# A change to a kernel

A Trainium2 kernel in Tile for eight cores. Each change is traced through the code before it is run; then its result is given, and at the end why.

## The inputs

From the reference program:

~~~python
kernel_name = 'mk_xattn_ffn_d1_seqx_r4_3042fd'
~~~

The reference program's inputs, by name, type and shape, before any split over the cores:

~~~text
x: bfloat16 [4, 512, 512]
ctx_2048: bfloat16 [4, 512, 512]
L0_ffn_Wr: bfloat16 [512, 8]
L0_ffn_Wg: bfloat16 [8, 512, 512]
L0_ffn_Wu: bfloat16 [8, 512, 512]
L0_ffn_Wd: bfloat16 [8, 512, 512]
~~~

## The kernel

This version passes the check below.

~~~python
from concourse import mybir, bass
from concourse.libnrt import (
    TRN2_NUM_CORES_PER_NODE,
    PhysicalAddress,
    get_dma_mask_from_physical,
    logical_to_physical_core_id,
)
from concourse.masks import make_identity
F = mybir.dt.float32
B = mybir.dt.bfloat16
U32 = mybir.dt.uint32
I32 = mybir.dt.int32
A = mybir.AluOpType
AF = mybir.ActivationFunctionType
X = mybir.AxisListType.X
C1 = 52
KC = 24576.0
def core_rank(phys, node):
    return [logical_to_physical_core_id(c, node, trn_type="TRN2") for c in range(TRN2_NUM_CORES_PER_NODE)].index(phys)
def route(phys, node, rank):
    me = core_rank(phys, node)
    dst = logical_to_physical_core_id(me - me % 8 + rank, node, trn_type="TRN2")
    return PhysicalAddress.from_phys(dst), get_dma_mask_from_physical(phys, dst)
def arms_needed():
    n = TRN2_NUM_CORES_PER_NODE
    maps = [[logical_to_physical_core_id(c, node, trn_type="TRN2") for c in range(n)] for node in range(4)]
    if all(m == maps[0] for m in maps):
        return n
    return 2 * n if maps[0] == maps[2] and maps[1] == maps[3] else 4 * n
def input_shard_spec():
    return {
        "x": (("core_a", "core_b"), "hbm", None),
        "ctx_2048": (("core_a", "core_b"), "hbm", None),
    }
def kernel(tc, ins, outs):
    nc = tc.nc
    out = outs[0]
    groups = [list(range(8))]
    with tc.sbuf_pool(name="sb", bufs=1) as sb, tc.psum_pool(name="ps", bufs=2) as pp:
        every = sb.tile([128, 2, 8, 2, 256], B, name="every")
        cx = [sb.tile([128, 2, n], B, name="cx%d" % n) for n in (512, 528)]
        ident = sb.tile([128, 128], B, name="ident")
        make_identity(nc, ident[:])
        nc.vector.memset(every[:, 0, 1:8].rearrange("p b c d -> p (b c d)").bitcast(F), 0.0)
        nc.gpsimd.memset(every[:, 1, 1:8].rearrange("p b c d -> p (b c d)").bitcast(F), 0.0)
        with tc.collective(replica_groups=groups, shared_outs=[every[:], cx[0][:], cx[1][:]], sems=10) as cc:
            with tc.manual_schedule():
                program(tc, ins, out, sb, pp, cc, every, cx, ident)
def program(tc, ins, out, sb, pp, cc, every, cx, ident):
        nc = tc.nc
        V, S, G, T = nc.vector, nc.scalar, nc.gpsimd, nc.tensor
        POOL = mybir.EngineType.Pool
        def psum(tag, shape, dt=F):
            return pp.tile(shape, dt, name="p" + tag, tag=tag)
        def warm(n, tag="mm"):
            p = psum(tag, [128, 512])
            for i in range(n):
                T.matmul(p[:], zf[:, 0:128], zf[:], start=True, stop=True)
        xb = sb.tile([128, 2, 512], B, name="xb")
        cb = sb.tile([128, 2, 512], B, name="cb")
        wr = sb.tile([128, 4, 9], B, name="wr")
        wg = sb.tile([128, 8, 4, 512], B, name="wg")
        wu = sb.tile([128, 8, 4, 512], B, name="wu")
        wd = sb.tile([128, 8, 4, 512], B, name="wd")
        for n in range(2):
            nc.sync.dma_start(out=cb[:, n], in_=ins["ctx_2048"][0, n * 128:n * 128 + 128])
        nc.sync.dma_start(out=xb[:], in_=ins["x"][0].rearrange("(a p) d -> p a d", p=128))
        nc.sync.dma_start(out=wr[:, :, 0:8], in_=ins["L0_ffn_Wr"][:].rearrange("(k p) e -> p k e", p=128))
        def load_gu(e):
            a = nc.sync.dma_start(out=wg[:, e], in_=ins["L0_ffn_Wg"][e].rearrange("(k p) f -> p k f", p=128))
            nc.sync.dma_start(out=wu[:, e], in_=ins["L0_ffn_Wu"][e].rearrange("(k p) f -> p k f", p=128))
            return a
        load_gu(0)
        load_gu(1)
        S.preload_act_table(AF.Sqrt)
        eps = sb.tile([128, 1], F, name="eps")
        V.memset(eps[:], 1e-5)
        zf = sb.tile([128, 512], B, name="zf")
        V.memset(zf[:], 0.0)
        sc9 = sb.tile([128, 2, 9], F, name="sc9")
        V.memset(sc9[:], 1.0)
        ones = sb.tile([128, 128], B, name="ones")
        G.memset(ones[:], 1.0)
        G.memset(wr[:, :, 8:9], -1.0 / 512)
        um = sb.tile([128, 128], B, name="um")
        G.affine_select(um[:], ones[:], [[1, 128]], A.is_gt, 0.0, base=0, channel_multiplier=-1)
        G.affine_select(um[:], um[:], [[1, 128]], A.not_equal, -128.0, base=0, channel_multiplier=-1)
        iop = sb.tile([128, 64], F, name="iop")
        G.iota(iop[:], [[1, 64]], base=-128, channel_multiplier=0, allow_small_or_imprecise_dtypes=True)
        G.memset(iop[:, C1:64], 4096.0)
        io8 = sb.tile([128, 8], U32, name="io8")
        G.iota(io8[:], [[1, 8]], base=0, channel_multiplier=0)
        sid = sb.tile([128, 1], F, name="sid")
        for h in range(2):
            G.iota(sid[64 * h:64 * h + 64], [[0, 1]], base=-128, channel_multiplier=1, allow_small_or_imprecise_dtypes=True)
            G.affine_select(sid[64 * h:64 * h + 64], sid[64 * h:64 * h + 64], [[0, 1]], A.is_ge, 4096.0,
                            base=C1 - 1, channel_multiplier=-1)
        hT = sb.tile([128, 8, 4, 2, 64], B, name="hT")
        warm(3)
        cam = sb.tile([128, 8], B, name="cam")
        st = sb.tile([128, 2, 6], F, name="st")
        mv = sb.tile([128, 2, 2], F, name="mv")
        nm1 = sb.tile([128, 2], F, name="nm1")
        sd1 = sb.tile([128, 2], F, name="sd1")
        rs1 = sb.tile([128, 2], F, name="rs1")
        xc = sb.tile([128, 2, 512], F, name="xc")
        cmx = sb.tile([8, 1], F, name="cmx")
        cdg = sb.tile([8, 8], B, name="cdg")
        csafe = sb.tile([128, 8], F, name="csafe")
        cs1 = sb.tile([128, 8], F, name="cs1")
        own = sb.tile([128, 1040], B, name="own")
        cdq0 = own[:, 1024:1040].bitcast(F)
        csum = sb.tile([128, 8], F, name="csum")
        xT = sb.tile([128, 4, 2, 128], B, name="xT")
        cmT = psum("g", [8, 128], B)
        cbp = psum("g", [128, 8])
        csp = psum("u", [128, 8])
        pxT = psum("u", [128, 4, 2, 128], B)
        for n in range(2):
            V.tensor_reduce(cam[:, 4 * n:4 * n + 4], cb[:, n].rearrange("p (k c) -> p k c", k=4), X, A.max,
                            apply_absolute_value=True)
        T.transpose(cmT[:], cam[:], ident[:])
        for k in range(4):
            for i in range(2):
                T.transpose(pxT[:, k, i], xb[:, i, k * 128:k * 128 + 128], ident[:])
        S.copy(xT[:], pxT[:])
        V.bn_stats(st[:, 0], xb[:, 0])
        V.tensor_reduce(cmx[:], cmT[:], X, A.max)
        V.bn_aggr(mv[:, 0], st[:, 0])
        V.tensor_scalar(cdg[:], ident[0:8, 0:8], cmx[:], None, A.mult)
        T.matmul(cbp[:], ones[0:8, :], cdg[:], start=True, stop=True)
        V.tensor_scalar(nm1[:, 0:1], mv[:, 0, 0:1], -1.0, None, A.mult)
        G.tensor_scalar(xc[:, 0], xb[:, 0], nm1[:, 0:1], 1.0, A.add, A.mult)
        V.bn_stats(st[:, 1], xb[:, 1])
        V.tensor_scalar(csafe[:], cbp[:], 1e-6, None, A.max)
        V.bn_aggr(mv[:, 1], st[:, 1])
        V.reciprocal(cs1[:], csafe[:])
        V.tensor_scalar(nm1[:, 1:2], mv[:, 1, 0:1], -1.0, None, A.mult)
        G.tensor_scalar(xc[:, 1], xb[:, 1], nm1[:, 1:2], 1.0, A.add, A.mult)
        V.tensor_scalar(cs1[:], cs1[:], 448.0, None, A.mult)
        V.tensor_scalar(cdq0, csafe[:], 1.0 / 448.0, None, A.mult)
        S.activation(sd1[:], mv[:, :, 1], AF.Sqrt, bias=eps[:], scale=1.0)
        V.reciprocal(rs1[:], sd1[:])
        for k in range(4):
            T.matmul(csp[:], ones[:], wr[:, k, 0:8], start=(k == 0), stop=(k == 3))
        warm(12)
        cq = sb.tile([128, 2, 2, 2, 128], F, name="cq")
        ct = sb.tile([128, 2, 512], B, name="ct")
        cd = sb.tile([128, 2, 512], B, name="cd")
        xq = sb.tile([128, 2, 4, 128], F, name="xq")
        xt = sb.tile([128, 2, 512], B, name="xt")
        xd = sb.tile([128, 2, 512], B, name="xd")
        xr = sb.tile([128, 2, 4, 128], B, name="xr")
        xv = sb.tile([128, 2, 4, 128], B, name="xv")
        xam = sb.tile([128, 2, 4], F, name="xam")
        xsafe = sb.tile([128, 2, 4], F, name="xsafe")
        xs1 = sb.tile([128, 2, 4], F, name="xs1")
        co = [own[:, 512 * h:512 * h + 512] for h in range(2)]
        cqf = [cq[:, h].rearrange("p a b c -> p (a b c)") for h in range(2)]
        xqf = [xq[:, h].rearrange("p b c -> p (b c)") for h in range(2)]
        xrf = [xr[:, h].rearrange("p b c -> p (b c)") for h in range(2)]
        rsb = rs1[:].unsqueeze(2).broadcast_to([128, 2, 4])
        def scale_act(o, i, s):
            S.activation(o, i, AF.Copy, scale=s)
        def scale_pool(o, i, s):
            G.tensor_scalar(o, i, s, 1.0, A.mult, A.mult)
        def times17(t, q):
            G.tensor_scalar(t, q, 17.0, 1.0, A.mult, A.mult)
        def absmax(i):
            V.tensor_reduce(xam[:, i], xc[:, i].rearrange("p (k c) -> p k c", k=4), X, A.max, apply_absolute_value=True)
        def rest(d, q, t):
            V.tensor_tensor(d, q, t, A.subtract)
        def join(r, t, d):
            V.tensor_tensor(r, t, d, A.add)
        def floor_ulp(r):
            return V.tensor_scalar(r, r, KC, KC, A.add, A.subtract)
        def cquant(h):
            for n in range(2):
                for kk in range(2):
                    k = 2 * h + kk
                    scale_act(cq[:, h, n, kk], cb[:, n, k * 128:k * 128 + 128], cs1[:, n * 4 + k:n * 4 + k + 1])
        cquant(1)
        times17(ct[:, 1], cqf[1])
        cquant(0)
        times17(ct[:, 0], cqf[0])
        G.tensor_tensor(cd[:, 0], cqf[0], ct[:, 0], A.subtract)
        absmax(0)
        absmax(1)
        V.tensor_tensor(xsafe[:], xam[:], rsb, A.mult)
        V.tensor_copy(csum[:], csp[:])
        V.tensor_scalar(xsafe[:], xsafe[:], 1e-4, None, A.max)
        V.reciprocal(xs1[:], xsafe[:])
        V.scalar_tensor_tensor(xs1[:], xs1[:], 448.0, rsb, A.mult, A.mult)
        for i in range(2):
            for k in range(4):
                scale_act(xq[:, i, k], xc[:, i, k * 128:k * 128 + 128], xs1[:, i, k:k + 1])
            if i == 1:
                S.activation(xt[:, 1], xqf[1], AF.Copy, scale=17.0)
        rest(cd[:, 1], cqf[1], ct[:, 1])
        join(co[1], ct[:, 1], cd[:, 1])
        V.tensor_scalar(sc9[:, :, 0:8].rearrange("p a (k h) -> p a k h", h=2),
                        xsafe[:].unsqueeze(3).broadcast_to([128, 2, 4, 2]), 1.0 / 448.0, None, A.mult)
        floor_ulp(co[1])
        V.tensor_scalar(xt[:, 0], xqf[0], 17.0, None, A.mult)
        join(co[0], ct[:, 0], cd[:, 0])
        last_round = floor_ulp(co[0])
        parts = ((1, slice(512, 1040)), (0, slice(0, 512)))
        for arm in tc.SwitchCoreId([POOL], n=arms_needed()):
            phys = int(arm) % TRN2_NUM_CORES_PER_NODE
            rank = arm.logical % 8
            for n, part in parts:
                for to in (rank ^ 1, rank):
                    pa, mask = route(phys, arm.node_id_4, to)
                    cc.remote_dma(cx[n][:, rank % 2], own[:, part], remote_sem=cc.sems[8 + n], pid=pa.pnc,
                                  routing_id=pa.rid, dma_engine_mask=mask)
        for n, part in parts:
            cc.wait_inc(cc.sems[8 + n], 32, acquire=[cx[n][:]])
        gate = load_gu(2)
        tc.add_manual_dep(gate.ins, last_round.ins.name,
                          mybir.DependencyInfo(mybir.DependencyClass.Sync, mybir.DependencyReason.DATA),
                          reason="the swap goes first")
        for e in range(3, 8):
            load_gu(e)
        for j in range(2):
            for e in range(8):
                nc.sync.dma_start(
                    out=wd[:, e, :, j * 256:(j + 1) * 256],
                    in_=ins["L0_ffn_Wd"][e, :, j * 256:(j + 1) * 256].rearrange("(k p) f -> p k f", p=128))
        cdqk = sb.tile([128, 4, 4], F, name="cdqk")
        mw = sb.tile([128, 4, 4, 9], F, name="mw")
        ms = sb.tile([128, 4, 9], F, name="ms")
        mhl = sb.tile([128, 4, 2, 9], B, name="mhl")
        wqT = sb.tile([128, 4, 4, 128], B, name="wqT")
        xrT = sb.tile([128, 4, 2, 128], B, name="xrT")
        xvT = sb.tile([128, 4, 2, 128], B, name="xvT")
        mp = psum("g", [128, 4, 4, 9])
        KS = (2, 3, 0, 1)
        def cblk(k, n):
            at = (n % 2) * 256 + (k % 2) * 128
            return cx[k // 2][:, n // 2, at:at + 128]
        cps = {}
        def cturn(k, tag):
            cps[k] = psum(tag, [128, 4, 128], B)
            for n in range(4):
                T.transpose(cps[k][:, n], cblk(k, n), ident[:])
        def cevac(k, eng, ns=range(4)):
            if eng is V:
                V.tensor_tensor(wqT[:, k], cps[k][:], cdqk[:, k].unsqueeze(2).broadcast_to([128, 4, 128]), A.mult)
            else:
                for n in ns:
                    scale_act(wqT[:, k, n], cps[k][:, n], cdqk[:, k, n:n + 1])
        def turn(dst, src, i, tag, eng):
            p = psum(tag, [128, 4, 128], B)
            for k in range(4):
                T.transpose(p[:, k], src[:, i, k], ident[:])
            if eng is V:
                V.tensor_copy(dst[:, :, i], p[:])
            else:
                S.copy(dst[:, :, i], p[:])
        def project(k):
            for n in range(4):
                T.matmul(mp[:, k, n], cblk(k, n), wr[:, n], start=True, stop=True)
        aps = [psum("mm", [128, 512]) for i in range(2)]
        def attn(i, ks):
            for k in ks:
                T.matmul(aps[i][:], xvT[:, k, i], wqT[:, k].rearrange("p a b -> p (a b)"), start=False,
                         stop=(k == KS[3]))
        warm(3, "u")
        project(2)
        project(3)
        cturn(2, "tp")
        cturn(3, "tp")
        warm(1, "u")
        project(0)
        project(1)
        for a in range(2):
            V.tensor_copy(cdqk[:, :, 2 * a:2 * a + 2],
                          cx[1][:, a, 512:528].bitcast(F).rearrange("p (n k) -> p k n", k=4))
        rest(xd[:, 0], xqf[0], xt[:, 0])
        join(xrf[0], xt[:, 0], xd[:, 0])
        rest(xd[:, 1], xqf[1], xt[:, 1])
        floor_ulp(xrf[0])
        join(xrf[1], xt[:, 1], xd[:, 1])
        V.tensor_tensor(mw[:], mp[:], cdqk[:].unsqueeze(3).broadcast_to([128, 4, 4, 9]), A.mult)
        floor_ulp(xrf[1])
        V.tensor_reduce(ms[:], mw[:].rearrange("p k n e -> p k e n"), X, A.add)
        for i in range(2):
            for k in range(4 - i):
                scale_pool(xv[:, i, k], xr[:, i, k], sc9[:, i, 2 * k:2 * k + 1])
        cevac(2, S)
        cevac(3, S)
        for i in range(2):
            T.matmul(aps[i][:], ident[:], xb[:, i], start=True, stop=False)
        rp = psum("g", [128, 2, 9, 9])
        for i in range(2):
            for k in range(4):
                T.matmul(rp[:, i, 8], xT[:, k, i], wr[:, k], start=(k == 0), stop=(k == 3))
        turn(xrT, xr, 0, "u", S)
        scale_act(xv[:, 1, 3], xr[:, 1, 3], sc9[:, 1, 6:7])
        V.tensor_copy(mhl[:, :, 0], ms[:])
        cturn(0, "tp")
        V.tensor_tensor(mhl[:, :, 1], ms[:], mhl[:, :, 0], A.subtract)
        turn(xrT, xr, 1, "u", V)
        cturn(1, "tp")
        cevac(0, S, (0, 1))
        turn(xvT, xv, 0, "u", S)
        cevac(0, S, (2, 3))
        for i in range(2):
            for k in range(4):
                T.matmul(rp[:, i, 2 * k:2 * k + 2], xrT[:, k, i], mhl[:, k], start=True, stop=True)
        cevac(1, V)
        attn(0, KS[:1])
        turn(xvT, xv, 1, "u", S)
        attn(0, KS[1:])
        attn(1, KS[:2])
        zs = sb.tile([128, 2, 9, 9], F, name="zs")
        V.tensor_tensor(zs[:], rp[:], sc9[:].unsqueeze(3).broadcast_to([128, 2, 9, 9]), A.mult)
        raw = sb.tile([128, 2, 9], F, name="raw")
        V.tensor_reduce(raw[:], zs[:].rearrange("p a g e -> p a e g"), X, A.add)
        z = sb.tile([128, 2, 8], F, name="z")
        top = sb.tile([128, 2, 8], F, name="top")
        idx = sb.tile([128, 2, 8], U32, name="idx")
        for i in range(2):
            V.scalar_tensor_tensor(z[:, i], csum[:], raw[:, i, 8:9], raw[:, i, 0:8], A.mult, A.add)
        for i in range(2):
            V.max(top[:, i], z[:, i])
        for i in range(2):
            V.max_index(idx[:, i], top[:, i], z[:, i])
        m12 = sb.tile([128, 2, 2, 8], F, name="m12")
        V.tensor_tensor(m12[:], io8[:].unsqueeze(1).unsqueeze(1).broadcast_to([128, 2, 2, 8]),
                        idx[:, :, 0:2].rearrange("p i j -> p j i").unsqueeze(3).broadcast_to([128, 2, 2, 8]), A.is_equal)
        mk = sb.tile([128, 2, 8], B, name="mk")
        V.tensor_tensor(mk[:], m12[:, 0], m12[:, 1], A.add)
        wsl = sb.tile([128, 8], F, name="wsl")
        G.memset(wsl[:], 0.0)
        G.memset(hT[:, :, :, :, C1:64], 0.0)
        most = sb.tile([128, 1], I32, name="most")
        pos = psum("g", [128, 2, 8])
        load = psum("u", [128, 2, 8])
        T.matmul(pos[:], um[:], mk[:], start=True, stop=True)
        T.matmul(load[:], ones[:], mk[:], start=True, stop=True)
        attn(1, KS[2:])
        warm(9, "tp")
        x2 = sb.tile([128, 2, 512], F, name="x2")
        x2n = sb.tile([128, 2, 512], B, name="x2n")
        st2 = sb.tile([128, 2, 6], F, name="st2")
        mv2 = sb.tile([128, 2, 2], F, name="mv2")
        sd2 = sb.tile([128, 2], F, name="sd2")
        rs2 = sb.tile([128, 2], F, name="rs2")
        nm2 = sb.tile([128, 2], F, name="nm2")
        poss = sb.tile([128, 2, 8], F, name="poss")
        def place(pr, at):
            V.tensor_tensor(pm[:, :, 2 * pr:2 * pr + 2], iop[:, 0:C1].unsqueeze(1).unsqueeze(1).broadcast_to([128, 2, 2, C1]),
                            at[:, :, 2 * pr:2 * pr + 2].unsqueeze(3).broadcast_to([128, 2, 2, C1]), A.is_equal)
        pm = sb.tile([128, 2, 8, C1], B, name="pm")
        pt = sb.tile([128, 2, 4, 128], B, name="pt")
        V.bn_stats(st2[:, 0], aps[0][:])
        V.bn_aggr(mv2[:, 0], st2[:, 0])
        place(0, pos)
        V.bn_stats(st2[:, 1], aps[1][:])
        S.copy(x2[:, 0], aps[0][:])
        V.bn_aggr(mv2[:, 1], st2[:, 1])
        S.activation(sd2[:], mv2[:, :, 1], AF.Sqrt, bias=eps[:], scale=1.0)
        S.copy(x2[:, 1], aps[1][:])
        S.preload_act_table(AF.Silu)
        V.tensor_reduce(most[:], load[:].rearrange("p a e -> p (a e)"), X, A.max)
        V.reciprocal(rs2[:], sd2[:])
        V.scalar_tensor_tensor(nm2[:], mv2[:, :, 0], -1.0, rs2[:], A.mult, A.mult)
        def norm(eng, i, c):
            eng.tensor_scalar(x2n[:, i, c], x2[:, i, c], rs2[:, i:i + 1], nm2[:, i:i + 1], A.mult, A.add)
        norm(G, 0, slice(0, 384))
        norm(V, 0, slice(384, 512))
        norm(V, 1, slice(0, 512))
        V.tensor_copy(poss[:], pos[:])
        mrs = []
        for i in range(2):
            mr = sb.tile([128, 4, 2, 64], B, name="mr%d" % i)
            mk3 = mk[:, i].rearrange("p (a b) -> p a b", b=2)
            for h in range(2):
                G.tensor_copy(mr[:, :, h], mk3[:, :, h if i == 0 else 1 - h].unsqueeze(2).broadcast_to([128, 4, 64]))
            mrs.append(mr)
        xg = sb.tile([128, 4, 4, 4, C1], B, name="xg")
        def gather(pr):
            for h in range(2):
                gp = [psum(("tp", "mm")[i], [128, 2, 2, C1]) for i in range(2)]
                for i in range(2):
                    for k in (2 * h, 2 * h + 1):
                        T.matmul(gp[i][:, k % 2], x2n[:, i, k * 128:k * 128 + 128], pm[:, i, 2 * pr:2 * pr + 2],
                                 start=True, stop=True)
                S.copy(xg[:, 2 * h:2 * h + 2, pr, 0:4:3], gp[0][:])
                V.tensor_copy(xg[:, 2 * h:2 * h + 2, pr, 1:3], gp[1][:])
        gap = sb.tile([128, 2], F, name="gap")
        th = sb.tile([128, 2], F, name="th")
        w12 = sb.tile([128, 2, 2], F, name="w12")
        wm = sb.tile([128, 2, 2, 8], F, name="wm")
        wts = sb.tile([128, 2, 8], B, name="wts")
        def route_weights():
            V.tensor_tensor(gap[:], top[:, :, 0], top[:, :, 1], A.subtract)
            V.scalar_tensor_tensor(gap[:], gap[:], 0.5, rs2[:], A.mult, A.mult)
            S.activation(th[:], gap[:], AF.Tanh)
            V.tensor_scalar(w12[:, 0], th[:], 0.5, 0.5, A.mult, A.add)
            V.tensor_scalar(w12[:, 1], th[:], -0.5, 0.5, A.mult, A.add)
            V.tensor_tensor(wm[:], m12[:], w12[:].unsqueeze(3).broadcast_to([128, 2, 2, 8]), A.mult)
            V.tensor_tensor(wts[:], wm[:, 0], wm[:, 1], A.add)
        def slot_weights():
            wsp = psum("mm", [128, 8])
            for e in range(8):
                for h in range(2):
                    i = h if e % 2 == 0 else 1 - h
                    T.matmul(wsp[64 * h:64 * h + C1, e:e + 1], pm[:, i, e], wts[:, i, e:e + 1], start=True, stop=True)
            for h in range(2):
                V.tensor_copy(wsl[64 * h:64 * h + C1], wsp[64 * h:64 * h + C1])
        def return_map(i):
            ptp = psum("mm", [128, 4, 128])
            for q in range(4):
                T.matmul(ptp[:, q], mrs[i][:, q].rearrange("p a b -> p (a b)"), um[:], start=True, stop=True)
            V.tensor_scalar(pt[:, i], ptp[:], sid[:], None, A.is_equal)
        yp = sb.tile([128, 2, 4, 2, 256], B, name="yp")
        def gate_up(e):
            pr, par = e // 2, e % 2
            pg = psum("g", [128, 4, 2 * C1])
            pu = psum("u", [128, 4, 2 * C1])
            for w, p in ((wg, pg), (wu, pu)):
                for f in range(4):
                    for k in range(4):
                        T.matmul(p[:, f], w[:, e, k, f * 128:f * 128 + 128],
                                 xg[:, k, pr, 2 * par:2 * par + 2].rearrange("p a b -> p (a b)"),
                                 start=(k == 0), stop=(k == 3))
            sg = sb.tile([128, 4, 2 * C1], B, name="sg", bufs=2)
            S.activation(sg[:], pg[:], AF.Silu)
            V.tensor_tensor(hT[:, e, :, :, 0:C1], pu[:].rearrange("p f (a b) -> p f a b", a=2),
                            sg[:].rearrange("p f (a b) -> p f a b", a=2), A.mult)
        def down(j, e):
            pr, par = e // 2, e % 2
            if j and e == 7:
                for c, eng in ((0, V), (1, S)):
                    py = psum(("g", "u")[c], [128, 128])
                    for f in range(4):
                        T.matmul(py[:], hT[:, e, f].rearrange("p a b -> p (a b)"),
                                 wd[:, e, f, 256 + c * 128:256 + c * 128 + 128], start=(f == 0), stop=(f == 3))
                    for p, at in ((slice(0, 64), par), (slice(64, 128), 1 - par)):
                        o = yp[p, j, pr, at, c * 128:c * 128 + 128]
                        if c:
                            S.activation(o, py[p], AF.Copy, scale=wsl[p, e:e + 1])
                        else:
                            V.tensor_scalar(o, py[p], wsl[p, e:e + 1], None, A.mult)
                return
            py = psum(("g", "u", "tp")[e % 3], [128, 256])
            for f in range(4):
                T.matmul(py[:], hT[:, e, f].rearrange("p a b -> p (a b)"), wd[:, e, f, j * 256:j * 256 + 256],
                         start=(f == 0), stop=(f == 3))
            for p, at in ((slice(0, 64), par), (slice(64, 128), 1 - par)):
                if e % 2:
                    V.tensor_scalar(yp[p, j, pr, at], py[p], wsl[p, e:e + 1], None, A.mult)
                else:
                    S.activation(yp[p, j, pr, at], py[p], AF.Copy, scale=wsl[p, e:e + 1])
        def combine(j):
            po = [psum("mm", [128, 256]) for i in range(2)]
            for qs in ((0, 1, 2), (3,)):
                for i in range(2):
                    for q in qs:
                        T.matmul(po[i][:], pt[:, i, q], yp[:, j, q, i], start=(q == 0), stop=(q == 3))
            for i in range(2):
                V.tensor_tensor(every[:, j, 0, i], po[i][:], x2[:, i, j * 256:j * 256 + 256], A.add)
        REST = 128 - C1
        def spill():
            iox = sb.tile([128, REST], F, name="iox")
            G.iota(iox[:], [[1, REST]], base=C1 - 128, channel_multiplier=0, allow_small_or_imprecise_dtypes=True)
            sp = sb.tile([128, 16], F, name="spos")
            px = sb.tile([128, REST], B, name="px")
            pxt = sb.tile([128, 128], B, name="pxt")
            xe = sb.tile([128, 4, REST], B, name="xe")
            he = sb.tile([128, 4, REST], B, name="he")
            se = sb.tile([128, 4, REST], B, name="se")
            ye = sb.tile([128, 512], B, name="ye")
            we = sb.tile([128, 1], F, name="we")
            def one(i, e):
                V.tensor_scalar(px[:], iox[:], sp[:, bass.ds(i * 8 + e, 1)], None, A.is_equal)
                tg = psum("tp", [128, 4, REST])
                for k in range(4):
                    T.matmul(tg[:, k], x2n[:, bass.ds(i, 1), k * 128:k * 128 + 128].rearrange("p a c -> p (a c)"),
                             px[:], start=True, stop=True)
                V.tensor_copy(xe[:], tg[:])
                tp = psum("mm", [128, 128], B)
                T.transpose(tp[0:REST], px[:], ident[:])
                V.tensor_copy(pxt[0:REST], tp[0:REST])
                tw = psum("mm", [128, 1])
                T.matmul(tw[0:REST], px[:], wts[:, bass.ds(i, 1), bass.ds(e, 1)].rearrange("p a e -> p (a e)"),
                         start=True, stop=True)
                V.tensor_copy(we[0:REST], tw[0:REST])
                pg = psum("g", [128, 4, REST])
                pu = psum("u", [128, 4, REST])
                for w, p in ((wg, pg), (wu, pu)):
                    for f in range(4):
                        for k in range(4):
                            T.matmul(p[:, f], w[:, bass.ds(e, 1), k, f * 128:f * 128 + 128].rearrange(
                                "p a c -> p (a c)"), xe[:, k], start=(k == 0), stop=(k == 3))
                S.activation(se[:], pg[:], AF.Silu)
                V.tensor_tensor(he[:], pu[:], se[:], A.mult)
                ty = psum("tp", [128, 512])
                for f in range(4):
                    T.matmul(ty[0:REST], he[:, f], wd[:, bass.ds(e, 1), f].rearrange("p a c -> p (a c)"),
                             start=(f == 0), stop=(f == 3))
                S.activation(ye[0:REST], ty[0:REST], AF.Copy, scale=we[0:REST])
                to = psum("mm", [128, 512])
                T.matmul(to[:], pxt[0:REST], ye[0:REST], start=True, stop=True)
                mine = x2[:, bass.ds(i, 1)].rearrange("p a c -> p (a c)")
                V.tensor_tensor(mine, to[:], mine, A.add)
            at = psum("g", [128, 16])
            T.matmul(at[:], um[:], mk[:].rearrange("p a e -> p (a e)"), start=True, stop=True)
            V.tensor_copy(sp[:], at[:])
            cnt = sb.tile([128, 16], I32, name="cnt")
            V.tensor_copy(cnt[:], load[:].rearrange("p a e -> p (a e)"))
            route_weights()
            with tc.For_i(0, 2, 1) as i:
                with tc.For_i(0, 8, 1) as e:
                    count = nc.values_load(cnt[0:1, bass.ds(i * 8 + e, 1)], min_val=0, max_val=128)
                    with tc.If(count > C1):
                        one(i, e)
        gather(0)
        deepest = nc.values_load(most[0:1, 0:1], min_val=0, max_val=128)
        with tc.If(deepest > C1):
            spill()
        for pr in range(1, 4):
            place(pr, poss)
        for e in range(8):
            gate_up(e)
            if e in (0, 2, 4):
                gather(e // 2 + 1)
            elif e == 1:
                route_weights()
            elif e == 5:
                slot_weights()
            elif e > 5:
                return_map(e - 6)
        of = out[:].flatten_outer_dims().rearrange("(r a p) d -> p r a d", r=8, p=128)
        pieces = [[(slice(64 * h, 64 * h + 64), a) for a in range(2) for h in range(2)] for j in range(2)]
        def collect(j):
            for arm in tc.SwitchCoreId([POOL], n=arms_needed()):
                phys = int(arm) % TRN2_NUM_CORES_PER_NODE
                rank = arm.logical % 8
                if rank:
                    pa, mask = route(phys, arm.node_id_4, 0)
                    for n, (h, a) in enumerate(pieces[j]):
                        cc.remote_dma(every[h, j, rank, a], every[h, j, 0, a], remote_sem=cc.sems[4 * j + n], pid=pa.pnc,
                                      routing_id=pa.rid, dma_engine_mask=mask)
                else:
                    cc.wait_entry_barrier(synchronizes=[every[:, j]])
                    n = 0
                    for r in range(1, 8):
                        src = logical_to_physical_core_id(arm.logical + r, arm.node_id_4, trn_type="TRN2")
                        n += bin(get_dma_mask_from_physical(src, phys)).count("1")
                    for m, (h, a) in enumerate(pieces[j]):
                        cc.wait_inc(cc.sems[4 * j + m], n, acquire=[every[h, j, 1:8, a]])
            cols = slice(j * 256, j * 256 + 256)
            nc.sync.dma_start(out=of[:, 0, :, cols], in_=every[:, j, 0])
            for h, a in pieces[j]:
                nc.sync.dma_start(out=of[h, 1:8, a, cols], in_=every[h, j, 1:8, a])
        for e in range(8):
            down(0, e)
        down(1, 0)
        combine(0)
        collect(0)
        for e in range(1, 8):
            down(1, e)
        combine(1)
        collect(1)
~~~

## The check

Each version is built for the chip and then run in the instruction-level simulator with its race detector on. The run must end, and the outputs must be finite and agree with the reference within bounds. A version can fail by a data race, a semaphore race, a deadlock, NaN or inf, wrong values, a read of memory that it has not written, or a refusal by the build. The simulator fills memory that was never written with NaN and refuses most reads of bytes that still belong to an earlier tile. Tile gives a tile its slot at its first write; tiles of one tag take their slots in the order in which the code first writes them, while other ready work may be reordered; a deadlock over slots is found when the kernel is built.

## Change 1, to the kernel above

~~~diff
--- before.py
+++ after.py
@@ -114,23 +114,24 @@
         xT = sb.tile([128, 4, 2, 128], B, name="xT")
         cmT = psum("g", [8, 128], B)
         cbp = psum("g", [128, 8])
-        csp = psum("u", [128, 8])
-        pxT = psum("u", [128, 4, 2, 128], B)
+        csp = psum("tp", [128, 8])
+        pxT = [psum("u", [128, 2, 2, 128], B) for h in range(2)]
         for n in range(2):
             V.tensor_reduce(cam[:, 4 * n:4 * n + 4], cb[:, n].rearrange("p (k c) -> p k c", k=4), X, A.max,
                             apply_absolute_value=True)
         T.transpose(cmT[:], cam[:], ident[:])
         for k in range(4):
             for i in range(2):
-                T.transpose(pxT[:, k, i], xb[:, i, k * 128:k * 128 + 128], ident[:])
-        S.copy(xT[:], pxT[:])
+                T.transpose(pxT[k // 2][:, k % 2, i], xb[:, i, k * 128:k * 128 + 128], ident[:])
+        S.copy(xT[:, 0:2], pxT[0][:])
         V.bn_stats(st[:, 0], xb[:, 0])
         V.tensor_reduce(cmx[:], cmT[:], X, A.max)
         V.bn_aggr(mv[:, 0], st[:, 0])
         V.tensor_scalar(cdg[:], ident[0:8, 0:8], cmx[:], None, A.mult)
+        V.tensor_scalar(nm1[:, 0:1], mv[:, 0, 0:1], -1.0, None, A.mult)
+        S.activation(xc[:, 0], xb[:, 0], AF.Identity, bias=nm1[:, 0:1], scale=1.0)
+        S.copy(xT[:, 2:4], pxT[1][:])
         T.matmul(cbp[:], ones[0:8, :], cdg[:], start=True, stop=True)
-        V.tensor_scalar(nm1[:, 0:1], mv[:, 0, 0:1], -1.0, None, A.mult)
-        G.tensor_scalar(xc[:, 0], xb[:, 0], nm1[:, 0:1], 1.0, A.add, A.mult)
         V.bn_stats(st[:, 1], xb[:, 1])
         V.tensor_scalar(csafe[:], cbp[:], 1e-6, None, A.max)
         V.bn_aggr(mv[:, 1], st[:, 1])
@@ -334,13 +335,25 @@
         wsl = sb.tile([128, 8], F, name="wsl")
         G.memset(wsl[:], 0.0)
         G.memset(hT[:, :, :, :, C1:64], 0.0)
+        mrs = []
+        for i in range(2):
+            mr = sb.tile([128, 4, 2, 64], B, name="mr%d" % i)
+            mk3 = mk[:, i].rearrange("p (a b) -> p a b", b=2)
+            for h in range(2):
+                G.tensor_copy(mr[:, :, h], mk3[:, :, h if i == 0 else 1 - h].unsqueeze(2).broadcast_to([128, 4, 64]))
+            mrs.append(mr)
         most = sb.tile([128, 1], I32, name="most")
         pos = psum("g", [128, 2, 8])
         load = psum("u", [128, 2, 8])
         T.matmul(pos[:], um[:], mk[:], start=True, stop=True)
         T.matmul(load[:], ones[:], mk[:], start=True, stop=True)
         attn(1, KS[2:])
-        warm(9, "tp")
+        warm(4, "tp")
+        ptp = [psum("gu"[i], [128, 4, 128]) for i in range(2)]
+        for i in range(2):
+            for q in range(4):
+                T.matmul(ptp[i][:, q], mrs[i][:, q].rearrange("p a b -> p (a b)"), um[:], start=True, stop=True)
+        warm(3, "tp")
         x2 = sb.tile([128, 2, 512], F, name="x2")
         x2n = sb.tile([128, 2, 512], B, name="x2n")
         st2 = sb.tile([128, 2, 6], F, name="st2")
@@ -372,13 +385,8 @@
         norm(V, 0, slice(384, 512))
         norm(V, 1, slice(0, 512))
         V.tensor_copy(poss[:], pos[:])
-        mrs = []
-        for i in range(2):
-            mr = sb.tile([128, 4, 2, 64], B, name="mr%d" % i)
-            mk3 = mk[:, i].rearrange("p (a b) -> p a b", b=2)
-            for h in range(2):
-                G.tensor_copy(mr[:, :, h], mk3[:, :, h if i == 0 else 1 - h].unsqueeze(2).broadcast_to([128, 4, 64]))
-            mrs.append(mr)
+        cnt = sb.tile([128, 16], I32, name="cnt")
+        V.tensor_copy(cnt[:], load[:].rearrange("p a e -> p (a e)"))
         xg = sb.tile([128, 4, 4, 4, C1], B, name="xg")
         def gather(pr):
             for h in range(2):
@@ -411,10 +419,7 @@
             for h in range(2):
                 V.tensor_copy(wsl[64 * h:64 * h + C1], wsp[64 * h:64 * h + C1])
         def return_map(i):
-            ptp = psum("mm", [128, 4, 128])
-            for q in range(4):
-                T.matmul(ptp[:, q], mrs[i][:, q].rearrange("p a b -> p (a b)"), um[:], start=True, stop=True)
-            V.tensor_scalar(pt[:, i], ptp[:], sid[:], None, A.is_equal)
+            V.tensor_scalar(pt[:, i], ptp[i][:], sid[:], None, A.is_equal)
         yp = sb.tile([128, 2, 4, 2, 256], B, name="yp")
         def gate_up(e):
             pr, par = e // 2, e % 2
@@ -506,11 +511,9 @@
                 T.matmul(to[:], pxt[0:REST], ye[0:REST], start=True, stop=True)
                 mine = x2[:, bass.ds(i, 1)].rearrange("p a c -> p (a c)")
                 V.tensor_tensor(mine, to[:], mine, A.add)
-            at = psum("g", [128, 16])
+            at = psum("tp", [128, 16])
             T.matmul(at[:], um[:], mk[:].rearrange("p a e -> p (a e)"), start=True, stop=True)
             V.tensor_copy(sp[:], at[:])
-            cnt = sb.tile([128, 16], I32, name="cnt")
-            V.tensor_copy(cnt[:], load[:].rearrange("p a e -> p (a e)"))
             route_weights()
             with tc.For_i(0, 2, 1) as i:
                 with tc.For_i(0, 8, 1) as e:
@@ -523,6 +526,8 @@
             spill()
         for pr in range(1, 4):
             place(pr, poss)
+        for i in range(2):
+            return_map(i)
         for e in range(8):
             gate_up(e)
             if e in (0, 2, 4):
@@ -531,8 +536,6 @@
                 route_weights()
             elif e == 5:
                 slot_weights()
-            elif e > 5:
-                return_map(e - 6)
         of = out[:].flatten_outer_dims().rearrange("(r a p) d -> p r a d", r=8, p=128)
         pieces = [[(slice(64 * h, 64 * h + 64), a) for a in range(2) for h in range(2)] for j in range(2)]
         def collect(j):
~~~

### Trace

1. Hunks in the diff's order.
 - Hunk 1a: `csp` moves from tag "u" to "tp". `pxT` becomes two "u" tiles [128, 2, 2, 128] bf16, 1024 bytes per partition each.
 - Hunk 1b: the transposes index `pxT[k // 2][:, k % 2, i]`, and two `S.copy` calls fill `xT[:, 0:2]` and `xT[:, 2:4]`. `nm1[:, 0:1]` is written earlier. `xc[:, 0]` comes from a ScalarE `AF.Identity` instead of GpSimd.
 - Hunk 2: the `mrs` block moves up. `warm(9)` becomes `warm(4)` and `warm(3)` on "tp". Between them, eight matmuls fill `ptp[0]` (tag "g") and `ptp[1]` (tag "u").
 - Hunk 3: the old `mrs` block goes. `cnt` is allocated and written from `load` here.
 - Hunk 4: `return_map` keeps only the compare.
 - Hunk 5: in `spill`, `at` moves from "g" to "tp", and the `cnt` lines go.
 - Hunks 6, 7: both `return_map` calls move ahead of the `gate_up` loop.

2. Index coverage of `pxT`. k=0 goes to pxT[0][:, 0], k=1 to pxT[0][:, 1], k=2 to pxT[1][:, 0], k=3 to pxT[1][:, 1], each for i=0,1. The copies put tile 0 into xT k=0,1 and tile 1 into k=2,3. All of `xT[:, k, i]` read by `T.matmul(rp[:, i, 8], xT[:, k, i], wr[:, k], ...)` is written. The transposes keep bf16 in and bf16 out, each a contiguous even run.

3. Tag "u" early on. Its two slots take pxT[0] and pxT[1]. The next first write is `warm(3, "u")`, which needs pxT[0] released by `S.copy(xT[:, 0:2], pxT[0][:])`. `warm(1, "u")` can take pxT[1]'s slot, released by the second copy. That copy sits on ScalarE behind the Identity activation. Can the activation wait on TensorE work queued behind those warms? It waits on `nm1[:, 0:1]`. VectorE reaches that after the `cam` reductions, bn_stats, `cmx` (which needs the `cmT` transpose, first on TensorE), bn_aggr and `cdg`. None of these needs a later TensorE instruction, so there is no cycle.

4. Tag "tp" early on. `csp` takes one slot, is written by four matmuls from `start=(k == 0)`, and is read by `V.tensor_copy(csum[:], csp[:])`. `cturn(2, "tp")` takes the free slot and `cturn(3, "tp")` needs csp's. The csum copy stands behind both absmax calls and `xsafe`. absmax(0) needs `xc[:, 0]` from ScalarE, absmax(1) needs `xc[:, 1]` from GpSimd. Neither depends on `cturn`. The slot comes free.

5. Is the new activation legal and equal in value? It reads bf16 SBUF, writes fp32 SBUF, and its bias is a [128, 1] fp32 operand. The Trainium skill's ScalarE page gives func(scale * in + bias) with a single-rounding fused multiply-add, and lists identity as filler in every table set. With scale 1.0 this is xb - mean rounded once, as `A.add` followed by multiplying by 1.0 gave. `nm1[:, 0:1]` is written one line before its read; the second column is a separate write and its GpSimd reader is unchanged.

6. ScalarE neighbours: the `sd1` Sqrt and `cquant` follow. `cquant` needs `cs1`, which needs `cbp`; the matmul for `cbp` now follows the nm1 line in text, but on TensorE it still comes after the transposes and needs only `cdg`. Nothing waits backwards.

7. Early `mrs`. `mk` is written by `V.tensor_tensor(mk[:], m12[:, 0], m12[:, 1], A.add)` above, `um` much earlier. Each mr has both halves h=0,1 written, all [128, 4, 2, 64]. The ptp matmuls read 128 columns per q, fully written. On GpSimd the copies come after the two memsets and before `norm(G, 0, ...)`; they wait only for `mk`. All operands are SBUF.

8. Slots for `ptp`. Tag "g" sequence: mp, rp, pos, ptp[0]. pos takes mp's slot (last read `mw`), ptp[0] takes rp's (last read `zs`, which precedes mk on VectorE). Tag "u": the xvT turns for i=0 and 1, then load, ptp[1]. load takes the first turn's slot, ptp[1] the second's, released by that turn's ScalarE copy. TensorE's `attn(1, KS[:2])` already depends on the copied `xvT`. Each ptp is 4*128*4 = 2048 bytes, one bank exactly. Every q uses start=True on separate columns with no further accumulation, so cleared bits cost nothing. The aps groups still open earlier lie in "mm" banks, so no first matmul clears them.

9. The two warms on "tp": `warm(4)` and `warm(3)` take the slots of cps[0] and cps[1]. Their evacuations `cevac(0, S, ...)` and `cevac(1, V)` precede, and attn needs their results. No reader exists for the warm tiles, so gather's "tp" tile waits only for their matmuls.

10. The suspicious part: ptp now lives across the conditional. Suppose `spill` runs. Inside `one`, `pg` takes one "g" slot and `pu` one "u" slot per trip. One slot of each tag is held by ptp until `return_map`, after the block. Does the other come free beforehand? "g": pos is last read by `V.tensor_copy(poss[:], pos[:])`, before the block. "u": load is read by `most` and by the new `V.tensor_copy(cnt[:], load[:]...)`, both before the block. `at`, once on "g", is now on "tp". So pg uses pos's bank and pu uses load's on trips (0,0), (0,7) and (1,7) alike, each read by Silu or `he` before the next trip.

11. "tp" inside the spill: gather(0) filled two tiles, both evacuated by ScalarE. `at` takes one, read into `sp`; tg and ty then take turns, tg read into `xe` and ty into `ye`. "mm" is as before. `cnt` is now the enclosing variable, with no assignment left in `spill`; all 16 columns are written before `nc.values_load(cnt[0:1, ...])`. Counts up to 128 convert exactly.

12. `return_map` now. `ptp` is no longer local to it, so the closure finds the list. It reads ptp[i], `sid` and writes `pt[:, i]`, read only in `combine`. VectorE runs place(1..3), both compares, then the gate_up products. gate_up(0) takes pos's or a spill-freed bank; gate_up(1)'s pg can take ptp[0]'s, released by a compare with no dependence on gate_up. No cycle. The compare has one PSUM tensor input and an SBUF pointer scalar, writing bf16 to SBUF; that is allowed. The loop's removed `elif e > 5` branch takes both old calls with it, and i=0,1 are both covered.

13. Collectives and semaphores are untouched; `every`, `own` and `cx` keep their writers. SBUF growth is nil, as `mrs` and `cnt` are only moved.

14. Weighing: no fault was found. The riskiest new access is the read of `ptp[i]` after the conditional block while pg and pu cycle in the same tags; it is closed by `V.tensor_copy(cnt[:], load[:]...)` together with the `poss` copy, which free the other slot of each tag beforehand. What remains is the builder's handling of a PSUM tile live across a loop, which the lines do not show. The forecast is a pass.

Verdict before the run: it passes the check (chance of passing: 87 in 100).

### Result

The version passed the check.

## Why change 1 passed

A near version deadlocked:

~~~text
concourse.bass_interp.DeadlockException: Deadlock detected!
Tile pu_1654 (needed by I-1578, BassTileConditionalBlock from kernel.py::525) is waiting for a slot of tag 'u' of pool 'ps' (bufs=2); all of that tag's slots are held by pu_1491, pu_1502.
If the tiles on a line above must be live at the same time, raise bufs= for their tag or give some of them another tag.
Core 0, ins I-1698, InstTensorTensor from kernel.py::366 deadlocked waiting for instruction I-1578, BassTileConditionalBlock from kernel.py::525 to start in instruction I-1698
[cut]
~~~

From that version to this one:

~~~diff
--- before.py
+++ after.py
@@ -386,4 +386,6 @@
         norm(V, 1, slice(0, 512))
         V.tensor_copy(poss[:], pos[:])
+        cnt = sb.tile([128, 16], I32, name="cnt")
+        V.tensor_copy(cnt[:], load[:].rearrange("p a e -> p (a e)"))
         xg = sb.tile([128, 4, 4, 4, C1], B, name="xg")
         def gather(pr):
@@ -513,6 +515,4 @@
             T.matmul(at[:], um[:], mk[:].rearrange("p a e -> p (a e)"), start=True, stop=True)
             V.tensor_copy(sp[:], at[:])
-            cnt = sb.tile([128, 16], I32, name="cnt")
-            V.tensor_copy(cnt[:], load[:].rearrange("p a e -> p (a e)"))
             route_weights()
             with tc.For_i(0, 2, 1) as i:
~~~

The place most likely to break was tag "u" across `with tc.If(deepest > C1):`. `ptp[1]` holds one of the two slots from its matmuls before the block until `return_map` after it. Inside the block, `one` asks for `pu = psum("u", [128, 4, REST])`, so the other slot, held by `load`, must be free before the block starts.

The line that frees it is `V.tensor_copy(cnt[:], load[:].rearrange("p a e -> p (a e)"))`, now placed before the block next to the `poss` copy. `load` is then last read before the block.

The near version kept that copy inside `spill`. Its message says a "pu" tile needed by a `BassTileConditionalBlock` waits on tag 'u' (bufs=2) with all slots held by `pu_1491` and `pu_1502`. The message gives only tags and numbers, but in code order the last two "u" tiles first written before the block are `load` and `ptp[1]`. The `ptp[1]` compare comes only after the block, and the `I-1698` TensorTensor, likely a `place` call, waits for the block to start.

The rule comes from the message and the code: Tile schedules the block as one unit, so the slots it needs must be free before it starts, and under `tc.manual_schedule()`, which keeps each engine's written order, a tile whose last read is inside or after the block still holds its slot then. Tag "g" is safe likewise: the `poss` copy ends `pos`, and `at` sits on "tp".

On a chip. No chip run of this version is shown, and a pass in the simulator leaves that open.

The trace in hindsight. The forecast was right. Step 10 decided it: it found one slot of each of "g" and "u" held by `ptp` through the block, then showed that `pos` and `load` are last read before it. No step's conclusion proves false here; step 3's words "first on TensorE" overlook the `warm(3)` matmuls written ahead of the `cmT` transpose, which need only `zf` and make no cycle. Recounted: each `ptp` tile is 4*128*4 = 2048 bytes, the warms are 4 and 3, and `ptp` takes eight matmuls. Step 14's open doubt, how the builder treats a PSUM tile live across the conditional and its loops, is settled by the pass for this code. The step had marked it as open.

To carry over. Under `tc.manual_schedule()`, when a change makes a PSUM tile live across a conditional block, count for each tag the tiles still live there against bufs, and check that the slots the block needs for the tiles it first writes are held only by tiles last read before the block; a read inside the block is too late.
